# A change to a kernel

A Trainium2 kernel in raw Bass. Each change is traced through the code before it is run; then its result is given, and at the end why.

## The inputs

From the reference program:

~~~python
kernel_name = 'mk_vit_tower_d4_tok_img768_r4_b3973d'
~~~

The reference program's inputs, by name, type and shape:

~~~text
x: float32 [16, 3, 96, 96]
L0_tok_W: float32 [192, 768]
L0_tok_b: float32 [192]
L0_tok_pos: float32 [1, 36, 192]
L0_attn_W_attn: float32 [192, 576]
L0_attn_b_attn: float32 [576]
L0_attn_W_proj: float32 [192, 192]
L0_attn_b_proj: float32 [192]
L0_ffn_router_w: float32 [192, 8]
L0_ffn_router_b: float32 [8]
L0_ffn_w1: float32 [8, 192, 512]
L0_ffn_w2: float32 [8, 192, 512]
L0_ffn_w3: float32 [8, 512, 192]
L1_attn_qkv_w: float32 [576, 192]
L1_attn_proj_w: float32 [192, 192]
L1_attn_proj_b: float32 [192]
L1_ffn_qkv_w: float32 [192, 2304]
L1_ffn_qkv_b: float32 [2304]
L1_ffn_q_norm_w: float32 [64]
L1_ffn_q_norm_b: float32 [64]
L1_ffn_k_norm_w: float32 [64]
L1_ffn_k_norm_b: float32 [64]
L1_ffn_wg_w: float32 [192, 10]
L1_ffn_wg0_w: float32 [192, 2]
L1_ffn_wg1_w: float32 [192, 2]
L1_ffn_proj_w: float32 [768, 192]
L1_ffn_proj_b: float32 [192]
L2_attn_gamma: float32 [192]
L2_attn_beta: float32 [192]
L2_attn_w_qkv: float32 [192, 2304]
L2_attn_w_out: float32 [768, 192]
L2_attn_b_out: float32 [192]
L2_ffn_w_router: float32 [8, 192]
L2_ffn_expert_bias: float32 [8]
L2_ffn_Wg: float32 [8, 384, 192]
L2_ffn_Wu: float32 [8, 384, 192]
L2_ffn_Wd: float32 [8, 192, 384]
L2_ffn_sg: float32 [384, 192]
L2_ffn_su: float32 [384, 192]
L2_ffn_sd: float32 [192, 384]
L3_attn_Wq: float32 [192, 192]
L3_attn_bq: float32 [192]
L3_attn_Wk: float32 [192, 192]
L3_attn_bk: float32 [192]
L3_attn_Wv: float32 [192, 192]
L3_attn_bv: float32 [192]
L3_attn_Wo: float32 [192, 192]
L3_attn_bo: float32 [192]
L3_ffn_router_w: float32 [16, 192]
L3_ffn_w1: float32 [192, 3072]
L3_ffn_w2: float32 [3072, 192]
~~~

## The kernel

This version passes the check below. Parts that the changes do not touch are left out, as marked.

~~~python
from contextlib import ExitStack
import numpy as np
import concourse.bass as bass
from concourse import mybir
# ... lines 5 to 10 stand in the diff
NC_ = 2
CR = (128, C - 128)
CB = (CR[0], CR[1] + 1)
TP = 96
NG = B * N // TP
TAU = 3
HB = 8
HN = HB * N
NB = N // TAU
TOKF = 768 // 128
VW = 64
# ... lines 22 to 28 left out
        self.fq = heads_of_group * dim
        self.fv = heads_of_group * slot
        self.rows = heads_of_group * stride
        self.tm, self.rope, self.qk_norm = token_major, rope, qk_norm
        self.mask, self.gated, self.double_ln = mask, gated, double_ln
        self.v0 = self.ng * 2 * self.fq
        self.width = self.v0 + self.ng * self.fv
        self.vparts = self.ng * self.fv // 384
        self.vpieces = 4 * self.vparts
        self.units = 2 * self.ng
        self.paired = dim == 16
        self.lag = 2 if qk_norm else 1 if token_major else 0
# ... lines 41 to 44 left out
class Moe:
    def __init__(self, name, slots, chunks, up, act, experts, topk, owner, lag):
        self.name, self.slots, self.chunks, self.up, self.act = name, slots, chunks, up, act
        self.experts, self.topk, self.owner, self.lag = experts, topk, owner, lag
# ... lines 49 to 52 left out
        self.units = slots * self.per
        self.width = chunks * 128 * (2 if up else 1)
    def unit(self, u):
        return u // self.per, u // self.chunks % 2, u % self.chunks
    def expert(self, u):
        s, _, ch = self.unit(u)
# ... lines 59 to 61 left out
    def at(self, i):
# ... lines 63 to 65 left out
        half, slot, ch = n // (2 * self.chunks), n // self.chunks % 2, n % self.chunks
        return self.units - 2 * self.per + slot * self.per + half * self.chunks + ch
    def place(self, u):
        return next(i for i in range(self.units) if self.at(i) == u)
# ... lines 70 to 72 left out
        return sum(self.starts_run(v) for v in range(i + 1)) - 1
    def starts_run(self, i):
        u, before = self.at(i), self.at(i - 1) if i else 0
        return i == 0 or (self.expert(u), self.unit(u)[1]) != (self.expert(before), self.unit(before)[1])
A0 = Attn("l0a", 3, 16, 32, N, True, rope=True, mask="causal")
A1 = Attn("l1f", 2, 64, 64, N, True, qk_norm=True, gated=True)
A2 = Attn("l2a", 2, 64, 64, N, False, double_ln=True)
# ... lines 80 to 82 left out
M2 = Moe("l2f", 9, 3, True, ACT.Silu, 8, 2, [e for e in [8, *range(8)] for _ in range(3)], 17)
# ... lines 84 to 86 left out
A0.then, A1.then, A2.then, A3.then = M0, None, M2, M3
# ... lines 88 to 93 left out
AM0 = {m.name: sum(x.weighted(u) for x in MOES[:i] for u in range(x.units)) for i, m in enumerate(MOES)}
SLOTS = [(m, s) for m in MOES for s in range(m.slots)]
RING = 2
PARTS = 9
# ... lines 98 to 103 stand in the diff
LN0 = [2 * i + 2 * sum(1 for k, a in STAGES[:i] if k == "attn" and a.double_ln) for i in range(len(STAGES))]
TAKEN = [2 * sum(1 for k, _ in STAGES[:i] if k == "attn") for i in range(len(STAGES) + 1)]
YN = [sum(1 for k, _ in STAGES[:i] if k != "moe") for i in range(len(STAGES) + 1)]
XV_N = {"l0a": 0, "l1f": 1, "l2a": 2, "l3a": 3}
CONSTS = ["ident", "posb", "bias0", "mh", "rope", "masks", "bias", "gb", "qn", "ebias", "wr0", "wr1", "wr2", "wr3", "sel"]
# ... lines 109 to 114 stand in the diff
    return MS0[m.name] + s
def slot_before(m, s):
# ... lines 117 to 121 left out
    return sum(SLOTS[i][0].per for i in range(n + 1))
def downs_through(n):
    m, s = SLOTS[n]
    return MU0[m.name] + max(m.place(u) for u in range(s * m.per, (s + 1) * m.per)) + 1
def mixed(m, i):
    return AM0[m.name] + sum(m.weighted(m.at(v)) for v in range(i + 1))
def bass_vit_tower(nc, t, out):
# ... lines 129 to 134 stand in the diff
        PSF = PS[:, :, :].rearrange("p b n -> p (b n)")
        OB = PS[:, 6:8, 0:HN // 2]
        def FB(j, part):
            return PS[:, 4 + 2 * j + part, 0:HN]
        def Y(g):
            return PS[0:TP, (2, 2, 3, 0, 0, 1)[g], (g % TAU % 2) * C:(g % TAU % 2 + 1) * C]
# ... lines 141 to 150 stand in the diff
        mv = sb("mv", [TP, NG, 2])
        var = sb("var", [TP, NG])
# ... lines 153 to 155 left out
        nhalf = sb("nhalf", [128, 16])
# ... lines 157 to 160 left out
        bias = sb("bias", [TP, 6, C])
        gb = sb("gb", [128, 4])
        qn = sb("qn", [128, 4])
        qs = sb("qs", [128, 4])
# ... lines 165 to 171 stand in the diff
        wg = sb("wg", [128, NC_, 3 * C])
        wgp = sb("wgp", [64, 3, C])
        RG = [sb(f"RG{r}", [128, NC_, WG_]) for r in range(RING)]
# ... lines 175 to 182 left out
        rl = sb("rl", [128, 4, 16 * 16])
        rs = sb("rs", [128, 8, 16])
        GP = sb("GP", [128, 2, 6, HB])
        GH = sb("GH", [2 * N, 2, 6, HB])
# ... lines 187 to 193 stand in the diff
        CB2 = sb("CB2", [TP, NG, 32], F32R)
        selr = sb("selr", [128, 24], F32R)
        CT = sb("CT", [128, B * N], F32R)
        with ExitStack() as place:
            def sb1(name, shape, dt=F32):
                return place.enter_context(nc.sbuf_tensor(name, shape, dt))
            QB = [sb1(f"QB{r}", [128, HB, 128]) for r in range(2)]
            KS = [sb1(f"KS{r}", [128, HN]) for r in range(2)]
            VS = sb1("VS", [128, HB, 768])
# ... lines 203 to 212 left out
        def weight(m, e, j):
# ... lines 214 to 218 left out
                flat, e = ACC[:, :, :].rearrange("p g f -> p (g f)"), e - 6
            return flat[:, e * B * N + HN * j:e * B * N + HN * (j + 1)]
# ... lines 221 to 226 stand in the diff
        WH.append(sb("WH1", [128, NC_, WG_], F32R))
        WL.append(sb("WL1", [128, NC_, WG_], F32R))
# ... lines 229 to 234 stand in the diff
            "ln_stats", "ln_rstd", "ln_normed", "ln_turned", "xt0_ready", "xt1_ready", "xv0_ready", "xv1_ready",
            "x_high", "x1_high", "x1_low", "x_split",
# ... lines 237 to 242 stand in the diff
            "comb_made", "ct_ready", "ct_sb", "cb_ready", "cb_sb0", "cb_sb1", "f_sb", "ysum_ready",
            "grid_ready", "grid_sb", "grid_s", "grid_e", "grid_o", "grid_turned", "grid_osb",
            "dve_step", "pool_step",
        )}
        in_att = {n: sem("in_att_" + n) for n in ("l0a", "grid", "l1f", "l2a", "l3a")}
# ... lines 248 to 267 left out
        def turned(j, c, lo, hi):
            return PS[lo:hi, 4 + 2 * j + c, 0:HN]
# ... lines 270 to 283 left out
        def tile(ap2, j, tau, width=TP):
            return ap2[:, HN * j + tau:HN * (j + 1):TAU]
        @block.sync
        def _(sp):
            for k in range(TOKF):
# ... lines 289 to 294 stand in the diff
                sp.dma_start(wp[a.name][:, :, :], t["wp_" + a.name]).then_inc(in_att[a.name], 16)
            def up_weights(m, s):
                w, r, before = m.width, s % RING, slot_before(m, s)
                if before is not None:
                    sp.wait_ge(S["gu_hi"], 2 * (before + 1))
                    sp.wait_ge(S["gu_lo"], 2 * (before + 1))
                sp.dma_start(RG[r][:, 0, 0:w], t["gu_" + m.name][s, 0:128]).then_inc(gu_in[r], 16)
                for half in (0, 64):
                    sp.dma_start(RG[r][half:half + 64, 1, 0:w], t["gu_" + m.name][s, 128:C]).then_inc(gu_in[r], 16)
            def down_weights(m, s):
                r, before = s % RING, slot_before(m, s)
                if before is not None:
                    sp.wait_ge(S["dn_hi"], before + 1)
                    sp.wait_ge(S["dn_lo"], before + 1)
                sp.dma_start(RD[r][:, 0:m.chunks * C], t["wd_" + m.name][s]).then_inc(dn_in[r], 16)
# ... lines 310 to 316 left out
            for c in range(NC_):
                sp.dma_start(wg[0:CB[c], c, :], t[f"wg_{c}"]).then_inc(in_att["grid"], 16)
            sp.dma_start(wgp[:, :, :], t["wgp"]).then_inc(in_att["grid"], 16)
# ... lines 320 to 324 left out
            sp.wait_ge(S["y_ready"], 2)
            qkv(A3)
            proj(A3)
            sp.wait_ge(S["gates_made"], 1)
            for hh in range(2):
                for par in range(2):
                    sp.dma_start(GH[N * hh:N * (hh + 1), par], GP[VW * par:VW * par + N, hh]).then_inc(S["gates_in"], 16)
            sp.wait_ge(S["v_ready"], V0["l2a"])
            sp.wait_ge(S["tm_ready"], TM0["l1f"] + A1.units)
# ... lines 334 to 344 left out
            for j in range(2):
                sp.wait_ge(S["h_out"], j + 1)
                sp.dma_start(out.rearrange("b n f -> (b n) f").rearrange("(j p t) f -> j p (t f)", j=2, t=TAU)[j],
                             H[:, TAU * j:TAU * (j + 1), :].rearrange("p t f -> p (t f)")).then_inc(S["out_written"], 16)
            sp.wait_ge(S["out_written"], 32)
        @block.tensor
# ... lines 351 to 357 stand in the diff
                    for c in range(NC_):
                        x = XN[:, TAU * j + tau, c * 128:c * 128 + CR[c]]
                        last = tr(PS[0:CR[c], 4 + 2 * j + c, tau * TP:(tau + 1) * TP], x, cst[0:TP, 0:TP])
                        if moe and c:
                            last = mm(PS[64:128, 5 + 2 * j, tau * TP:(tau + 1) * TP], x, cst[0:TP, 0:TP],
                                      start=True, stop=True)
# ... lines 364 to 370 stand in the diff
            def router(i, e, stage, j):
                wait_xt(stage, j)
                if j == 0:
                    pe.wait_ge(S["x_split"], 2 * MOES.index(STAGES[stage][1]) + 1)
# ... lines 375 to 380 left out
            def moe(m, stage):
                u0, mi = MU0[m.name], MOES.index(m)
                def hidden(u):
# ... lines 384 to 392 left out
                    for k in ((1, 0) if m.up else (0,)):
                        if m.up and u == 0 and k == 0:
                            pe.wait_ge(S["y_taken"], TAKEN[stage])
# ... lines 396 to 427 left out
                def down(i):
                    u = m.at(i)
                    s, j, ch = m.unit(u)
                    I = u0 + i
# ... lines 432 to 437 left out
                    W, hi, lo = DW[s % RING][:, ch], AH[I % PARTS][:, :], AL[I % PARTS][:, :]
# ... lines 439 to 444 left out
                    mm(FB(j, 1), both, lo, start=False, stop=final).then_inc(S["w3_done"], 1)
# ... lines 446 to 476 left out
            def attention(a, stage):
# ... lines 478 to 486 left out
                def token_major(u):
# ... lines 488 to 493 left out
                    if g == 0:
                        wait_xt(stage, j)
                    for tau in range(TAU):
                        for c in range(NC_):
                            last = mm(PSF[0:TP, 1024 + tau * 2 * a.fq:1024 + (tau + 1) * 2 * a.fq],
                                      tile(XT[0:CB[c], c, 0:B * N], j, tau),
# ... lines 500 to 505 stand in the diff
                    if a.tm:
                        pe.wait_ge(S["tm_done"], TM0[a.name] + u + 1)
# ... lines 508 to 512 left out
                    for k in range(2):
# ... lines 514 to 521 left out
                        elif a.paired:
                            wide = VW if k == 0 else a.fq
                            for r in range(2):
                                for c in range(NC_):
                                    off = (2 * g + k) * a.fq
# ... lines 527 to 532 stand in the diff
                                          TX[u % 2][:, (2 * tau + k) * a.fq:(2 * tau + k + 1) * a.fq],
                                          cst[0:TP, 0:TP])
                        else:
                            for c in range(NC_):
                                off = (2 * g + k) * a.fq
                                last = mm(PS[0:a.fq, k, 0:HN].rearrange("f (b n) -> f b n", b=HB), W[0:CB[c], c, off:off + a.fq],
                                          xv_half(c, j, CB[c]), start=(c == 0), stop=(c == NC_ - 1))
                    last.then_inc(S["qk_ready"], 1)
                def values(j, p):
                    pair, part = 4 * j + p // a.vparts, p % a.vparts
# ... lines 543 to 549 stand in the diff
                    last.then_inc(S["v_ready"], 1)
                def scores(u):
                    U = u0 + u
# ... lines 553 to 594 left out
                def output(tiles, groups):
                    for t6 in tiles:
                        for g in groups:
                            last = mm(Y(t6), tile(OT[0:a.fv, g * B * N:(g + 1) * B * N], t6 // TAU, t6 % TAU), P2[:, g, :],
# ... lines 599 to 605 stand in the diff
                for i in range(a.units + lag + 4):
                    if a.tm and i < a.units:
# ... lines 608 to 645 left out
            def grid_attention(stage):
                pe.wait_ge(in_att["grid"], 48)
                for i in range(NG):
# ... lines 649 to 651 left out
                    if ks == 0:
                        wait_xt(stage, j)
# ... lines 654 to 687 left out
            for i, (kind, arg) in enumerate(STAGES):
                if kind == "moe":
                    moe(arg, i)
                elif kind == "attn":
                    attention(arg, i)
                else:
                    grid_attention(i)
# ... lines 695 to 704 stand in the diff
                    xt_copy(copy, 0, j, kind == "grid").then_inc(S["xt0_ready"], 1)
                if kind == "attn":
                    copy(xv_half(0, j, 128).rearrange("k b (m t) -> k t b m", t=TAU),
                         PS[:, 4 + 2 * j, 0:HN].rearrange("k (t b m) -> k t b m", t=TAU, b=HB)).then_inc(S["xv0_ready"], 1)
            def evac_split(k, m, j):
# ... lines 710 to 712 left out
                act.wait_ge(S["ln_turned"], 2 * k + j + 1)
                if j == 0:
                    copy(XT[:, 0, cols], turned(j, 0, 0, 128)).then_inc(S["xt0_ready"], 1)
                copy(XT[0:64, 1, cols], turned(j, 1, 0, 64)).then_inc(S["xt1_ready"], 1)
                if j == 1:
                    act.wait_ge(S["xt0_ready"], XT0_N[k] + 2)
                copy(XH[:, cols], turned(j, 0, 0, 128)).then_inc(S["x_high"], 1)
                copy(X1[:, cols], turned(j, 1, 0, 128)).then_inc(S["x1_high"], 1)
            def up_high(m, s, part):
# ... lines 722 to 726 left out
                activation(WH[r][:, part, 0:m.width], RG[r][:, part, 0:m.width], ACT.Copy).then_inc(S["gu_hi"], 1)
            def down_high(m, s):
# ... lines 729 to 732 left out
                activation(DW[r][:, 0:m.chunks, 0:C], RD[r][:, 0:m.chunks * C].rearrange("p (k f) -> p k f", f=C),
                           ACT.Copy).then_inc(S["dn_hi"], 1)
            def moe(m, k):
                u0, mi = MU0[m.name], MOES.index(m)
                def gate(u):
# ... lines 738 to 743 left out
                    else:
                        if u >= 12 * m.rings:
                            act.wait_ge(S["ah_lo"], u0 + m.place(u - 12 * m.rings) + 1)
                        activation(af(m, u), PS[:, m.bank + u % 2, 0:HN], m.act).then_inc(S["a_ready"], 1)
                def high(i):
# ... lines 749 to 755 left out
                    activation(AH[I % PARTS][:, :], af(m, u), ACT.Copy).then_inc(S["ah_hi"], 1)
                def weights_turned():
                    act.wait_ge(S["ct_ready"], mi + 1)
                    e2 = 2 * m.experts
                    activation(CT[0:e2, :].rearrange("p (j n) -> p j n", j=2), PS[0:e2, 4:7:2, 0:HN],
                               ACT.Copy).then_inc(S["ct_sb"], 1)
                def spread(e):
                    act.wait_ge(S["cb_ready"], 16 * mi + 2 * e + 1)
                    activation(weight(m, e, 0), PS[:, 6, 0:HN], ACT.Copy).then_inc(cb_sb[0], 1)
# ... lines 765 to 795 left out
            def router_squares(i, w):
# ... lines 797 to 801 left out
                activation(x, x, ACT.Square, scale=4.0).then_inc(S["r_square"], 1)
                act.wait_ge(S["r_square"], n + 2)
                activation(x, x, ACT.Square).then_inc(S["r_exp"], 1)
            def router_exp(i, w, rows):
                act.wait_ge(S["r_shift"], i + 1)
                activation(rl[0:rows, 1, 0:w], rl[0:rows, 0, 0:w], ACT.Exp).then_inc(S["r_exp"], 1)
            def attention(a, stage):
                u0 = UNIT0[a.name]
                def keys(u):
# ... lines 811 to 831 left out
                    elif a.qk_norm:
                        activation(o, i, ACT.Identity, bias=qn[:, 3:4], scale=qn[:, 2:3]).then_inc(S["k_sb"], 1)
                    else:
                        activation(o, i, ACT.Copy).then_inc(S["k_sb"], 1)
                def queries(u):
# ... lines 837 to 841 left out
                    for h in range(a.hg):
# ... lines 843 to 845 left out
                        else:
                            rows = VW + a.fq
                            o = QB[u % 2][0:rows, 0:HB // 2, h * N:(h + 1) * N].rearrange("f i (m t) -> f t i m", t=TAU)
                            last = activation(o, PS[0:rows, 0, 0:HN // 2].rearrange("f (t i m) -> f t i m", t=TAU, m=NB), ACT.Copy,
                                              scale=mh[0:rows, h:h + 1])
                    last.then_inc(S["q_sb"], 1)
                def vals(j, p):
                    act.wait_ge(S["v_ready"], V0[a.name] + j * a.vpieces + p + 1)
                    o = 384 * (p % a.vparts)
                    activation(VS[:, 4 * j + p // a.vparts, o:o + 384], PS[:, 4 + 2 * j + p % 2, 0:384],
                               ACT.Copy).then_inc(S["v_sb"], 1)
# ... lines 857 to 861 left out
                def probs_turned(u):
# ... lines 863 to 867 left out
                    activation(view(PT[u % 2][:, :]), view(PS[:, 4, :]), ACT.Copy).then_inc(S["pt_sb"], 1)
                def outs(u):
# ... lines 870 to 873 left out
                    activation(OT[0:a.fv, o:o + HN].rearrange("f (i r n) -> f r i n", i=4, r=2),
                               OB[0:a.fv, :, :].rearrange("f r (i n) -> f r i n", i=4), ACT.Copy).then_inc(S["o_sb"], 1)
                def square(u):
                    n = u + 1
                    act.wait_ge(S["tm_ready"], TM0[a.name] + n)
                    if u >= 1:
                        act.wait_ge(S["tm_sum"], u)
                    activation(T2[:, :], PSF[0:TP, 1024:1024 + TAU * 256], ACT.Square).then_inc(S["tm_square"], 1)
                    act.wait_ge(S["qk_ready"], u0 + u - 1)
                    activation(TX[u % 2][:, :], PSF[0:TP, 1024:1024 + TAU * 256], ACT.Copy).then_inc(S["tm_taken"], 1)
                lag = a.lag
                for i in range(a.units + lag + 4):
                    if a.qk_norm and i < a.units:
                        square(i)
# ... lines 888 to 894 stand in the diff
                    for p in pieces(a, i):
                        vals(1, p)
# ... lines 897 to 901 left out
                        exps(i - lag - 1)
                    if 0 <= i - lag - 3 < a.units:
# ... lines 904 to 909 stand in the diff
                        down_high(a.then, 0)
                    if a is A0 and i == 7:
                        activation(selr[:, :], sel[:, 0:24], ACT.Copy)
# ... lines 913 to 917 left out
            def exponential(j):
                act.wait_ge(S["grid_s"], j + 1)
                e = sg1[:, 1, 0:108]
                activation(e, e, ACT.Exp, scale=0.25).then_inc(S["grid_e"], 1)
            def grid_attention(stage):
                for i in range(0, NG):
# ... lines 924 to 926 left out
                    activation(GQ[:, i * 576:(i + 1) * 576].rearrange("p (n w) -> p n w", n=2),
                               PS[0:TP, 2 * (i % 2):2 * (i % 2) + 2, 0:288], ACT.Copy).then_inc(S["grid_sb"], 1)
                    if i == NG - 2:
                        exponential(0)
                for j in range(2):
                    for g in range(TAU * j, TAU * (j + 1)):
                        act.wait_ge(S["grid_turned"], g + 1)
                        activation(GT[:, 3 * g * TP:3 * (g + 1) * TP], PS[0:64, 4 + g % 2, 0:3 * TP],
                                   ACT.Copy).then_inc(S["grid_osb"], 1)
# ... lines 936 to 940 left out
            for i, (kind, arg) in enumerate(STAGES):
                if kind == "moe":
                    moe(arg, i)
                    continue
# ... lines 945 to 951 stand in the diff
                    continue
                grid_attention(i)
        @block.vector
        def _(dve):
# ... lines 956 to 961 left out
            def statistics(n, src, j):
# ... lines 963 to 969 left out
                V.tensor_scalar(var[:, TAU * j:TAU * (j + 1)], mv[:, TAU * j:TAU * (j + 1), 1], EPS, None,
                                ALU.add).then_inc(S["ln_stats"], 1)
            def normalised(n, src, j):
                dve.wait_ge(S["ln_rstd"], n + 1)
                for g in range(TAU * j, TAU * (j + 1)):
                    last = V.tensor_scalar(XN[:, g, 0:C], src[:, g, 0:C], mv[:, g, 0:1], rstd[:, g:g + 1],
                                           ALU.subtract, ALU.mult)
# ... lines 977 to 989 stand in the diff
                kind, a = STAGES[k]
                double = kind == "attn" and a.double_ln
# ... lines 992 to 1005 left out
            def rotate(a, u):
# ... lines 1007 to 1018 left out
                V.tensor_tensor(TX[u % 2][:, 0:2 * TAU * VW].rearrange("p (n x) -> p n x", x=VW)[:, :, 0:a.fq],
                                T2[:, f2:2 * f2].rearrange("p (n x) -> p n x", x=a.fq),
                                t2.rearrange("p (n x) -> p n x", x=a.fq), ALU.add).then_inc(S["tm_done"], 1)
# ... lines 1022 to 1028 left out
            def second_half_in(k):
                kind, a = STAGES[k]
                if kind != "moe":
                    evac_xt(k, kind, a, 0)
                layer_norm(k, 1)
                if a is A0:
# ... lines 1035 to 1040 stand in the diff
                V.tensor_tensor(WL[r][:, part, 0:m.width], RG[r][:, part, 0:m.width],
                                WH[r][:, part, 0:m.width].bitcast(F32), ALU.subtract).then_inc(S["gu_lo"], 1)
            def down_low(m, s):
# ... lines 1044 to 1047 left out
                V.tensor_tensor(W[:, :, C:256], raw[:, :, 128:C], W[:, :, 128:C].bitcast(F32),
                                ALU.subtract).then_inc(S["dn_lo"], 1)
            def split_x(m, j):
                mi, cols = MOES.index(m), slice(HN * j, HN * (j + 1))
                dve.wait_ge(S["x_high"], 2 * mi + j + 1)
                V.tensor_tensor(XL[:, cols], turned(j, 0, 0, 128), XH[:, cols].bitcast(F32),
                                ALU.subtract).then_inc(S["x_split"], 1)
                dve.wait_ge(S["x1_high"], 2 * mi + j + 1)
                V.tensor_tensor(X1[64:128, cols], turned(j, 1, 64, 128), X1[64:128, cols].bitcast(F32),
                                ALU.subtract).then_inc(S["x1_low"], 1)
# ... lines 1058 to 1136 left out
            def router_scaled(m, view):
# ... lines 1138 to 1142 left out
                V.tensor_tensor(CB2[:, :, e:2 * e], c, CB2[:, :, 0:e].bitcast(F32),
                                ALU.subtract).then_inc(S["comb_made"], 1)
            def centre(n):
                c, g = n // A1.ng, n % A1.ng
                if n == 0:
                    dve.wait_ge(in_att["l1f"], 48)
# ... lines 1149 to 1156 left out
            def moe(m, k):
                u0, mi = MU0[m.name], MOES.index(m)
                def product(u):
                    U = u0 + u
                    dve.wait_ge(S["sg_ready"], SG0[m.name] + u + 1)
                    if u >= 12 * m.rings:
                        dve.wait_ge(S["ah_lo"], u0 + m.place(u - 12 * m.rings) + 1)
                    V.tensor_tensor(af(m, u), SG[u % 2][:, :], PS[:, 2 + u % 2, 0:HN], ALU.mult).then_inc(S["a_ready"], 1)
                def weigh(i):
# ... lines 1166 to 1168 left out
                    V.tensor_tensor(af(m, u), af(m, u), PS[:, m.run(i) % 2, 0:HN], ALU.mult).then_inc(S["am_ready"], 1)
                def low(i):
                    u, I = m.at(i), u0 + i
                    dve.wait_ge(S["ah_hi"], I + 1)
                    V.tensor_tensor(AL[I % PARTS][:, :], af(m, u), AH[I % PARTS][:, :].bitcast(F32),
                                    ALU.subtract).then_inc(S["ah_lo"], 1)
# ... lines 1175 to 1177 left out
                def second_half_split():
                    dve.wait_ge(S["ln_turned"], 2 * k + 2)
                    V.tensor_copy(XT[:, 0, HN:], turned(1, 0, 0, 128)).then_inc(S["xt0_ready"], 1)
                    split_x(m, 1)
                for u in range(m.units + m.lag):
                    if m.up and u < m.units:
                        product(u)
                    if u == 1:
                        second_half_split()
                    if u == 3:
                        view = router_shift(m)
                    if u == 4 and m is not M0:
                        router_half(m, view)
                    if u == (4 if m is M0 else 5):
# ... lines 1192 to 1216 left out
            def stream(k, j):
                kind, a = STAGES[k - 1] if k else ("patch", None)
# ... lines 1219 to 1226 left out
                elif kind == "moe":
                    dve.wait_ge(S["ysum_ready"], 2 * MOES.index(a) + j + 1)
                    g, pair, third = TAU * j, PS[0:TP, 4 + 2 * j, 0:2 * C], PS[0:TP, 5 + 2 * j, 0:C]
# ... lines 1230 to 1280 left out
            def attention(a, stage):
                u0 = UNIT0[a.name]
                def normalised_heads(u):
# ... lines 1284 to 1286 left out
                    V.tensor_tensor(tx, tx, ssq[:, 2, :].unsqueeze(2).to_broadcast([TP, 12, 64]),
                                    ALU.mult).then_inc(S["tm_done"], 1)
                def mean_square(u):
                    dve.wait_ge(S["tm_square"], u + 1)
                    link(V.tensor_reduce(ssq[:, 0, :], T2[:, :].rearrange("p (h d) -> p h d", d=64), X, ALU.add))
                    V.tensor_scalar(ssq[:, 1, :], ssq[:, 0, :], 1.0 / 64, EPS, ALU.mult, ALU.add).then_inc(S["tm_sum"], 1)
# ... lines 1293 to 1306 left out
                def shift(u):
# ... lines 1308 to 1319 left out
                    V.tensor_tensor(e, s, mx.unsqueeze(2).to_broadcast([a.rows, HB, N]),
                                    ALU.subtract).then_inc(S["s_taken"], 1)
                def norm(u):
# ... lines 1323 to 1328 left out
                    if a.gated:
# ... lines 1330 to 1332 left out
                        pairs = inv.rearrange("p (i r) -> p r i", r=2)
# ... lines 1334 to 1338 left out
                    V.tensor_tensor(PN[u % 2][0:a.rows, :, 0:N], e, inv.unsqueeze(2).to_broadcast([a.rows, HB, N]),
                                    ALU.mult).then_inc(S["p_sb"], 1)
                lag = a.lag
                for i in range(a.units + lag + 4):
# ... lines 1343 to 1357 left out
                        up_low(a.then, 0, i - 5)
                    if a.then and i == 7:
# ... lines 1360 to 1365 stand in the diff
                    dve.wait_ge(S["grid_sb"], 3 * j + 3)
                    prod, q, k = grid_product(j)
                    link(V.tensor_tensor(prod.rearrange("p (q k f) -> p q k f", q=3, k=3), q, k, ALU.mult))
# ... lines 1369 to 1374 left out
                    V.tensor_tensor(e3, s3, mx.unsqueeze(3).to_broadcast([TP, 3, 12, 3]),
                                    ALU.subtract).then_inc(S["grid_s"], 1)
# ... lines 1377 to 1391 left out
                                link(last)
                    last.then_inc(S["grid_o"], 1)
# ... lines 1394 to 1399 stand in the diff
            for i, (kind, arg) in enumerate(STAGES):
                if i == 0 or STAGES[i - 1][0] != "attn":
# ... lines 1402 to 1412 left out
        def _(pool):
# ... lines 1414 to 1433 left out
            for i, (kind, arg) in enumerate(STAGES):
                double, moe = kind == "attn" and arg.double_ln, kind == "moe"
                if arg is A0 or arg is A1:
                    pads(arg)
                for j in range(2):
                    for second in range(2 if double else 1):
                        pool.wait_ge(S["ln_stats"], n + 1)
                        r = rstd[:, TAU * j:TAU * (j + 1)]
                        G.tensor_tensor(r, var[:, TAU * j:TAU * (j + 1)], nhalf[0:TP, 0:TAU], ALU.pow).then_inc(S["ln_rstd"], 1)
# ... lines 1443 to 1447 left out
                if kind != "moe":
                    pool.wait_ge(S["ln_normed"], 2 * i + 2)
                    G.tensor_tensor(H[:, :, :], H[:, :, :], bias[:, 1 + y, :].unsqueeze(1).to_broadcast([TP, NG, C]),
                                    ALU.add).then_inc(S["bias_added"], 1)
                    y += 1
                elif arg.up:
                    mi, u0 = MOES.index(arg), MU0[arg.name]
                    for n_ in range(arg.units):
# ... lines 1456 to 1461 left out
                        G.tensor_tensor(af(arg, u), af(arg, u), weight(arg, e, j), ALU.mult).then_inc(S["am_ready"], 1)
                if kind == "attn" and arg.qk_norm:
                    for u in range(arg.units):
                        pool.wait_ge(S["tm_sum"], u + 1)
                        G.tensor_tensor(ssq[:, 2, :], ssq[:, 1, :], nhalf[0:TP, 0:12], ALU.pow).then_inc(S["tm_rstd"], 1)
def layouts(a):
# ... lines 1468 to 1472 left out
    def chunks(w, b=None):
        o = z(128, NC_, w.shape[1])
        for c in range(NC_):
            o[0:CR[c], c] = w[128 * c:128 * c + CR[c]]
        if b is not None:
            o[CR[1], 1] = b
        return o
    def attn(at, wq, wk, wv, wo, bq, bk, bv):
# ... lines 1481 to 1509 left out
    def moe(m, gate, up, down):
# ... lines 1511 to 1519 left out
    t["wr2"] = chunks(a["L2_ffn_w_router"].T)
    t["wr3"] = chunks(a["L3_ffn_router_w"].T)
    t["bias0"] = np.broadcast_to(a["L0_tok_b"], (TP, C))
# ... lines 1523 to 1529 stand in the diff
    t["ident"] = np.eye(128, dtype=f)
    sel = z(128, 24 + 64)
    for k in range(16):
# ... lines 1533 to 1567 left out
~~~

## The check

Each version is built for the chip and then run in the instruction-level simulator with its race detector on. The run must end, and the outputs must be finite and agree with the reference within bounds. A version can fail by a data race, a semaphore race, a deadlock, NaN or inf, wrong values, a read of memory that it has not written, or a refusal by the build. The simulator fills memory that was never written with NaN and refuses most reads of bytes that still belong to an earlier tile.

## Change 1, to the kernel above

~~~diff
--- before.py
+++ after.py
@@ -5,6 +5,7 @@
 ALU = mybir.AluOpType
 ACT = mybir.ActivationFunctionType
 F32 = mybir.dt.float32
+F32R = mybir.dt.float32r
 BF16 = mybir.dt.bfloat16
 X = mybir.AxisListType.X
 B, N, C = 16, 36, 192
@@ -98,6 +99,7 @@
 WG_ = 1024
 GRP = 14
 STAGES = [("attn", A0), ("moe", M0), ("grid", None), ("attn", A1), ("attn", A2), ("moe", M2), ("attn", A3), ("moe", M3)]
+XT1_N = [2 * sum(1 for k, a in STAGES[:i] if a is not A2) for i in range(len(STAGES))]
 XT0_N = [2 * sum(1 for k, a in STAGES[:i] if k != "attn" or a.tm) for i in range(len(STAGES))]
 PADDED = [A0, A1, A3]
 ROUTER = {"l0f": (0, 8), "l2f": (2, 8), "l3f": (3, 16)}
@@ -109,6 +111,9 @@
 def pieces(a, i):
     n = 4 if a.tm else 3
     return range(a.vpieces * (i - 1) // n, a.vpieces * i // n) if 1 <= i <= n else ()
+W2 = [(0, 1536, 2304), (1, 1536, 2304), (0, 0, 768), (1, 0, 768), (0, 768, 1536), (1, 768, 1536)]
+def w2_needed(col):
+    return next(2 * (i // 2 + 1) for i, (_, lo, hi) in enumerate(W2) if lo <= col < hi)
 def second_half(stage, a):
     return {A0: 3, A1: 4, A2: 6, A3: 3}[a]
 def slot_index(m, s):
@@ -129,6 +134,9 @@
     with ExitStack() as ctx:
         def sb(name, shape, dt=F32):
             return ctx.enter_context(nc.sbuf_tensor(name, shape, dt))
+        def over(name, shape):
+            with ExitStack() as place:
+                return place.enter_context(nc.sbuf_tensor(name, shape, F32R))
         def sem(name):
             return ctx.enter_context(nc.semaphore(name))
         PS = ctx.enter_context(nc.psum_tensor("PS", [128, 8, 512], F32))
@@ -141,10 +149,12 @@
         H = sb("H", [TP, NG, C])
         XN = sb("XN", [TP, NG, 256])
         XT = sb("XT", [128, NC_, B * N])
+        W2H = over("W2H", [128, NC_, A2.width])
         ACC = sb("ACC", [128, NG, C])
         BIG = sb("BIG", [128, TOKF * B * N])
         OT = sb("OT", [128, 6 * B * N])
         WTOK = OT[:, 0:TOKF * C].rearrange("p (k f) -> p k f", k=TOKF)
+        X2H = over("X2H", [128, NC_, B * VW])
         MIX = sb("MIX", [128, NC_ * B * VW])
         XV = MIX[:, :].rearrange("k (c n) -> k c n", c=NC_)
         st = sb("st", [TP, NG, 6])
@@ -165,7 +175,9 @@
         ebias = sb("ebias", [TP, 8])
         sel = sb("sel", [128, 24 + 64])
         wr = [sb(f"wr{i}", [128, NC_, e]) for i, e in enumerate((8, GRP, 8, 16))]
-        wqkv = {a.name: sb("wqkv_" + a.name, [128, NC_, a.width]) for a in (A0, A1)}
+        wqkv = {"l0a": sb("wqkv_l0a", [128, NC_, A0.width])}
+        W2L = over("W2L", [128, NC_, A2.width])
+        wqkv["l1f"] = sb("wqkv_l1f", [128, NC_, A1.width])
         wp = {a.name: sb("wp_" + a.name, [a.fv, a.ng, C]) for a in (A0, A1, A2)}
         wqkv["l3a"], wp["l3a"] = wqkv["l0a"], wp["l0a"]
         wqkv["l2a"] = wqkv["l1f"]
@@ -187,7 +199,6 @@
         maxp = sb("maxp", [TP, NG])
         top8 = sb("top8", [TP, NG, 8])
         sg1 = sb("sg1", [TP, 3, 216])
-        F32R = mybir.dt.float32r
         WH = [sb("WH0", [128, NC_, WG_], F32R)]
         WL = [sb("WL0", [128, NC_, WG_], F32R)]
         DW = [sb("DW0", [128, 4, 2 * C], F32R)]
@@ -221,6 +232,20 @@
         def picks(m, e):
             c = e if m.experts == 8 else 8 + e
             return selr[:, c:c + 1].to_broadcast([128, 128])
+        def w2_high(c, lo, hi):
+            return W2H[:, c, lo:hi]
+        def w2_low(c, lo, hi):
+            return W2L[:, c, lo:hi]
+        def x2(part, j):
+            x = (X2H[:, 0, :], XVL[:, :], X2H[:, 1, :])[part]
+            return x if j is None else x.rearrange("k (b n) -> k b n", b=B)[:, HB * j:HB * (j + 1), 0:N]
+        def x2_full(c, j):
+            x = XT[:, 0, HN * j:HN * (j + 1)] if c == 0 else rl[:, :, :].rearrange("p k e -> p (k e)")[:, HN * j:HN * (j + 1)]
+            return x.rearrange("k (b n) -> k b n", b=HB)
+        def by_time(x):
+            return x.rearrange("k b (m t) -> k t b m", t=TAU)
+        def turned_by_time(j, c, lo, hi):
+            return turned(j, c, lo, hi).rearrange("k (t b m) -> k t b m", t=TAU, b=HB)
         XH = sb("XH", [128, B * N], F32R)
         XL = sb("XL", [128, B * N], F32R)
         X1 = sb("X1", [128, B * N], F32R)
@@ -229,6 +254,7 @@
         DW.append(sb("DW1", [128, 4, 2 * C], F32R))
         AH = [sb(f"AH{r}", [128, HN], F32R) for r in range(PARTS)]
         AL = [sb(f"AL{r}", [128, HN], F32R) for r in range(PARTS)]
+        XVL = sb("XVL", [128, B * VW], F32R)
         S = {n: sem(n) for n in (
             "in_first", "in_const", "gu_in0", "gu_in1", "dn_in0", "dn_in1", "out_written", "h_out",
             "centred", "patch_summed", "pads",
@@ -237,6 +263,7 @@
             "tm_ready", "tm_square", "tm_taken", "tm_sum", "tm_rstd", "tm_done", "qk_ready", "q_sb", "k_sb", "v_ready", "v_sb",
             "s_ready", "s_taken", "e_ready", "p_sb", "pt_ready", "pt_sb", "o_ready", "o_sb", "y_ready",
             "bias_added", "y_taken", "qk_pads",
+            "w2_hi", "w2_lo", "x2_made", "x2_hi",
             "logits", "gates_made", "gates_in", "r_shift", "r_tanh", "r_half", "r_square", "r_exp",
             "g_ready", "sg_ready", "a_ready", "am_ready", "ah_hi", "ah_lo", "w3_done",
             "gu_hi", "gu_lo", "dn_hi", "dn_lo",
@@ -289,6 +316,11 @@
                 sp.dma_start(WTOK[:, k, :], t["wtok"][:, k, :]).then_inc(in_patch[k], 16)
                 sp.dma_start(BIG[:, k * B * N:(k + 1) * B * N], t["patch"][:, k, :]).then_inc(in_patch[k], 16)
             def qkv(a):
+                if a is A2:
+                    sp.dma_start(wqkv[a.name][:, 0, :], t["wqkv_l2a_0"]).then_inc(in_att[a.name], 16)
+                    for half in (0, 64):
+                        sp.dma_start(wqkv[a.name][half:half + 64, 1, :], t["wqkv_l2a_1"][0:64]).then_inc(in_att[a.name], 16)
+                    return
                 for c in range(NC_):
                     sp.dma_start(wqkv[a.name][0:CB[c], c, :], t[f"wqkv_{a.name}_{c}"]).then_inc(in_att[a.name], 16)
             def proj(a):
@@ -351,7 +383,7 @@
         def _(pe):
             mm, tr = nc.tensor.matmul, nc.tensor.transpose
             def turn(k, j):
-                moe = STAGES[k][0] == "moe"
+                moe = STAGES[k][0] == "moe" or STAGES[k][1] is A2
                 for tau in range(TAU):
                     if tau == 0:
                         pe.wait_ge(S["ln_normed"], 2 * k + j + 1)
@@ -364,7 +396,7 @@
                 last.then_inc(S["ln_turned"], 1)
             def wait_xt(k, j):
                 pe.wait_ge(S["xt0_ready"], XT0_N[k] + j + 1)
-                pe.wait_ge(S["xt1_ready"], 2 * k + j + 1)
+                pe.wait_ge(S["xt1_ready"], XT1_N[k] + j + 1)
             def wait_xv(a, j):
                 pe.wait_ge(S["xv0_ready"], 2 * XV_N[a.name] + j + 1)
                 pe.wait_ge(S["xv1_ready"], 2 * XV_N[a.name] + j + 1)
@@ -500,6 +532,10 @@
                                       W[0:CB[c], c, g * 2 * a.fq:(g + 1) * 2 * a.fq],
                                       start=(c == 0), stop=(c == NC_ - 1))
                     last.then_inc(S["tm_ready"], 1)
+                def split_products(o, pairs):
+                    for n, (w, x) in enumerate(pairs):
+                        last = mm(o, w, x, start=(n == 0), stop=(n == len(pairs) - 1))
+                    return last
                 def qk(u):
                     g, j = a.unit(u)
                     U = u0 + u
@@ -527,6 +563,13 @@
                                     last = mm(PS[VW * r:VW * r + wide, k, 0:HN // 2].rearrange("f (b n) -> f b n", n=N),
                                               W[0:CB[c], c, off:off + wide], xv_half(c, j, CB[c])[:, r:HB:2, :],
                                               start=(c == 0), stop=(c == NC_ - 1))
+                        elif a is A2:
+                            o = (2 * g + k) * a.fq
+                            pe.wait_ge(S["w2_lo"], w2_needed(o))
+                            last = split_products(PS[:, k, 0:HN].rearrange("f (b n) -> f b n", b=HB), [
+                                (w2_high(0, o, o + a.fq), x2(0, j)), (w2_high(0, o, o + a.fq), x2(1, j)),
+                                (w2_low(0, o, o + a.fq), x2(0, j)), (w2_high(1, o, o + a.fq), x2(2, j)),
+                                (w2_low(1, o, o + a.fq), x2(2, j))])
                         elif a.tm:
                             for tau in range(TAU):
                                 last = tr(PS[0:a.fq, k, tau * TP:(tau + 1) * TP],
@@ -543,7 +586,15 @@
                     wait_xv(a, j)
                     if p >= 2:
                         pe.wait_ge(S["v_sb"], V0[a.name] + j * a.vpieces + p - 1)
-                    for c in range(NC_):
+                    if a is A2:
+                        lo, rows = a.v0 + 384 * part, slice(2 * pair * VW, 2 * (pair + 1) * VW)
+                        hi = lo + 384
+                        pe.wait_ge(S["w2_lo"], w2_needed(lo))
+                        last = split_products(PS[:, 4 + 2 * j + p % 2, 0:384], [
+                            (x2(0, None)[:, rows], w2_high(0, lo, hi)), (x2(1, None)[:, rows], w2_high(0, lo, hi)),
+                            (x2(0, None)[:, rows], w2_low(0, lo, hi)), (x2(2, None)[:, rows], w2_high(1, lo, hi)),
+                            (x2(2, None)[:, rows], w2_low(1, lo, hi))])
+                    for c in range(0 if a is A2 else NC_):
                         last = mm(PS[:, 4 + 2 * j + p % 2, 0:384], XV[0:CB[c], c, 2 * pair * VW:2 * (pair + 1) * VW],
                                   W[0:CB[c], c, a.v0 + 384 * part:a.v0 + 384 * (part + 1)],
                                   start=(c == 0), stop=(c == NC_ - 1))
@@ -599,7 +650,7 @@
                                       start=(g == 0 and t6 % TAU != 1), stop=(g == a.ng - 1), skip_group_check=True)
                     return last
                 lag = a.lag
-                pe.wait_ge(in_att[a.name], 48)
+                pe.wait_ge(in_att[a.name], 64 if a is A2 else 48)
                 pe.wait_ge(S["in_const"], 16 * (len(consts) - FIRST))
                 if a.gated:
                     pe.wait_ge(S["centred"], 1)
@@ -695,10 +746,18 @@
         @block.scalar
         def _(act):
             activation = nc.scalar.activation
+            def x2_high(k, j):
+                for c in range(NC_):
+                    act.wait_ge(S["x2_made"], 2 * j + c + 1)
+                    activation(x2(2 * c, j), x2_full(c, j), ACT.Copy).then_inc(S["x2_hi"], 1)
+            def w2_split(n):
+                if n == 0:
+                    act.wait_ge(in_att["l2a"], 64)
+                    act.wait_ge(S["tm_sum"], A1.units)
+                c, lo, hi = W2[n]
+                activation(w2_high(c, lo, hi), wqkv["l2a"][:, c, lo:hi], ACT.Copy).then_inc(S["w2_hi"], 1)
             def evac_xt(k, kind, a, j):
                 def copy(o, i):
-                    if kind == "attn" and a.double_ln:
-                        return activation(o, i, ACT.Identity, bias=gb[:, 2:3], scale=gb[:, 0:1])
                     return activation(o, i, ACT.Copy)
                 act.wait_ge(S["ln_turned"], 2 * k + j + 1)
                 if kind != "attn" or a.tm:
@@ -888,7 +947,10 @@
                     if i == 0:
                         for p in range(a.vpieces):
                             if p == second_half(stage, a):
-                                evac_xt(stage, "attn", a, 1)
+                                if a is A2:
+                                    x2_high(stage, 1)
+                                else:
+                                    evac_xt(stage, "attn", a, 1)
                             vals(0, p)
                             if a.gated and p == 7:
                                 router_exp(1, HB * GRP, 128)
@@ -904,6 +966,9 @@
                         probs_turned(i - lag - 3)
                     if 0 <= i - lag - 4 < a.units:
                         outs(i - lag - 4)
+                    if a is A1 and i >= a.units + lag + 1:
+                        for n in range(2):
+                            w2_split(2 * (i - a.units - lag - 1) + n)
                     if a.then and 4 <= i < 6:
                         up_high(a.then, 0, i - 4)
                     if a.then and i == 6:
@@ -945,7 +1010,10 @@
                 y += 1
                 if arg is A3:
                     clear_pairs()
-                evac_xt(i, kind, arg, 0)
+                if arg is A2:
+                    x2_high(i, 0)
+                else:
+                    evac_xt(i, kind, arg, 0)
                 if kind == "attn":
                     act.wait_ge(S["in_const"], 16 * (len(consts) - FIRST))
                     attention(arg, i)
@@ -977,13 +1045,23 @@
                 return last
             def evac_xt(k, kind, a, j):
                 def copy(o, i):
-                    if kind == "attn" and a.double_ln:
-                        return V.tensor_scalar(o, i, gb[0:64, 1:2], gb[0:64, 3:4], ALU.mult, ALU.add)
                     return V.tensor_copy(o, i)
+                if a is A2:
+                    dve.wait_ge(S["ln_turned"], 2 * k + j + 1)
+                    for c in range(NC_):
+                        V.tensor_scalar(by_time(x2_full(c, j)), turned_by_time(j, c, 0, 128), gb[:, c:c + 1],
+                                        gb[:, 2 + c:3 + c], ALU.mult, ALU.add).then_inc(S["x2_made"], 1)
+                    for c in range(NC_):
+                        dve.wait_ge(S["x2_made"], 2 * j + c + 1)
+                        dve.wait_ge(S["x2_hi"], 2 * j + c + 1)
+                        rows = slice(64 * c, 128)
+                        V.tensor_tensor(x2(1 + c, j)[rows], x2_full(c, j)[rows], x2(2 * c, j)[rows].bitcast(F32),
+                                        ALU.subtract).then_inc(S[f"xv{c}_ready"], 1)
+                    return
                 dve.wait_ge(S["ln_turned"], 2 * k + j + 1)
                 xt_copy(copy, 1, j, kind == "grid").then_inc(S["xt1_ready"], 1)
                 if kind == "attn":
-                    dve.wait_ge(S["xt1_ready"], 2 * k + j + 1)
+                    dve.wait_ge(S["xt1_ready"], XT1_N[k] + j + 1)
                     V.tensor_copy(xv_half(1, j, CB[1]), XT[0:CB[1], 1, HN * j:HN * (j + 1)].rearrange("k (b n) -> k b n", b=HB)
                                   ).then_inc(S["xv1_ready"], 1)
             def layer_norm(k, j, parts=(0, 1, 2)):
@@ -1035,6 +1113,11 @@
                     first_rotation(a)
                 if kind != "moe":
                     evac_xt(k, kind, a, 1)
+            def w2_split(n):
+                dve.wait_ge(S["w2_hi"], n + 1)
+                c, lo, hi = W2[n]
+                V.tensor_tensor(w2_low(c, lo, hi), wqkv["l2a"][:, c, lo:hi], w2_high(c, lo, hi).bitcast(F32),
+                                ALU.subtract).then_inc(S["w2_lo"], 1)
             def up_low(m, s, part):
                 r = s % RING
                 dve.wait_ge(S["gu_hi"], 2 * slot_index(m, s) + part + 1)
@@ -1360,6 +1443,12 @@
                         down_low(a.then, 0)
                     if 0 <= i - a.first_out - 1 < 3:
                         layer_norm(stage + 1, 0, (i - a.first_out - 1,))
+                    if a is A1 and i >= a.units + lag + 2:
+                        for n in range(2):
+                            w2_split(2 * (i - a.units - lag - 2) + n)
+                    if a is A2 and i == 0:
+                        for n in range(4, 6):
+                            w2_split(n)
             def grid_attention():
                 qkv = GQ.rearrange("p (j k f) -> p j k f", j=2, k=3)
                 for j in range(2):
@@ -1394,6 +1483,7 @@
                     dve.wait_ge(S["grid_o"], j + 1)
             V.memset(CT[:, :].bitcast(F32), 0.0)
             V.memset(CB2[:, :, :].bitcast(F32), 0.0)
+            V.memset(XVL[:, :].bitcast(F32), 0.0)
             V.memset(MIX[:, :], 0.0)
             link(V.memset(XT[64:65, 1, :], 1.0))
             dve.wait_ge(S["in_first"], 16 * FIRST)
@@ -1523,7 +1613,9 @@
     t["bias"] = np.broadcast_to(np.stack([a[n] for n in (
         "L0_attn_b_proj", "L1_attn_proj_b", "L1_ffn_proj_b", "L2_attn_b_out", "L3_attn_bo")]), (TP, 5, C))
     t["posb"] = np.broadcast_to(a["L0_tok_pos"].reshape(1, NB, TAU, C), (HB, NB, TAU, C)).reshape(TP, TAU, C)
-    t["gb"] = np.concatenate([chunks(a[n][:, None])[:, :, 0] for n in ("L2_attn_gamma", "L2_attn_beta")], axis=1)
+    gb = np.concatenate([chunks(a[n][:, None])[:, :, 0] for n in ("L2_attn_gamma", "L2_attn_beta")], axis=1)
+    gb[64:, 1::2] = gb[0:64, 1::2]
+    t["gb"] = gb
     t["qn"] = np.stack([np.concatenate([a["L1_ffn_" + n]] * 2) for n in
                         ("q_norm_w", "q_norm_b", "k_norm_w", "k_norm_b")], axis=1)
     t["ebias"] = np.broadcast_to(a["L2_ffn_expert_bias"], (TP, 8))
~~~

### Trace

1. The hunks in order.
- `F32R` moves to module level.
- `XT1_N` counts `xt1_ready` without A2.
- `W2` and `w2_needed` cut A2's 2304 weight columns into six pieces.
- `over` allocates and releases, so that the next tensor shares the bytes: `W2H` before ACC/BIG, `X2H` before MIX, `W2L` before `wqkv_l1f`.
- New helpers `x2`, `x2_full` (XT chunk 0 and `rl`), `by_time`; new tensor `XVL`; new semaphores `w2_hi`, `w2_lo`, `x2_made`, `x2_hi`.
- SP loads l2a with the second chunk duplicated at partitions 0 and 64.
- PE: `turn` duplicates chunk 1 for A2; `qk` and `values` use five F32R products; the wait becomes 64.
- ACT: `x2_high`, `w2_split`. DVE: affine and low parts, `w2_split`, XVL memset.
- Host: `gb` is duplicated into rows 64 and up.

2. Overlay sizes. A2 has fq = fv = 2*64 = 128, and `W2` starts the values at 1536, so ng = 6 and the width is 1536 + 768 = 2304. `W2H` takes 2*2304*4 = 18432 bytes per partition. ACC is 6*192*4 = 4608 and BIG 6*576*4 = 13824, together 18432, an exact cover. `X2H` is 2*1024*4 = 8192, the same as MIX. `W2L` equals `wqkv_l1f`, which has A1's equal width. No overlay spills into OT or past the weight buffer.

3. `W2L` over `wqkv["l2a"]`: does the subtraction destroy an input? `wqkv["l2a"] = wqkv["l1f"]`, so out and in0 have identical addresses, element for element. ACT reads the raw piece first and increments `w2_hi`; DVE does `dve.wait_ge(S["w2_hi"], n + 1)` before overwriting it. The inputs start in quadrant 0, so the Vector quadrant warning does not arise.

4. Weight split order. `range(a.units + lag + 4)` ends at units+lag+3. ACT runs n = 0,1 at units+lag+1, 2,3 next, 4,5 last. DVE runs 0,1 at units+lag+2, 2,3 at units+lag+3, then 4,5 in A2 at i = 0. All six are produced. `w2_needed(1536)` = 2, `w2_needed(0)` = 4, `w2_needed(768)` = 6. The last query/key column block starts at 11*128 = 1408, which needs 6. Each `w2_lo` follows its `w2_hi`, so PE's single wait also covers `W2H`.

5. Can the split hang? ACT waits `in_att["l2a"]` for 64: three qkv DMAs and one proj DMA make 4*16. SP's visible waits before its later loads are `v_ready` at V0["l2a"] and A1's `tm_ready`, both finished earlier in A1. The exact place of `qkv(A2)` is left out. DVE waits on `w2_hi` only from units+lag+2, by when the last norm index, units-1, is past. No printed edge turns back.

6. Does `W2H` overwrite live ACC or BIG bytes? ACT waits `tm_sum` at A1.units, which orders DVE's reads of T2, wherever T2 lies. The last keys and queries have been taken before i = units+lag+1, so PE's TX reads are finished too. What aliases BIG inside A1 is left out. ACC serves `weight`; M2's `af` writes follow PE products issued after A2's matmuls. Matmuls start and complete in program order, as the Trainium skill says under TensorE, so the semaphores of those later products cover PE's `W2H` reads.

7. `turn` for A2 gives bank 5+2j rows 0 to 63 by transpose and 64 to 127 by `mm(PS[64:128, 5 + 2 * j, ...]`. DVE then reads `turned_by_time(j, c, 0, 128)`: all 128 rows are written for both c. The two halves are different quadrants, and this mm is a complete single product. `gb` columns are gamma0, gamma1, beta0, beta1; `gb[64:, 1::2]` fills columns 1 and 3, matching `gb[:, c]` and `gb[:, 2+c]`.

8. Activation trip j = 0. DVE writes `x2_full(0,0)` and `(1,0)`, `x2_made` 1, 2. ACT waits 1 and 2, writes X2H chunks 0 and 1, `x2_hi` 1, 2. DVE waits both, writes XVL, then rows 64:128 of X2H chunk 1 in place; starts are 0/0 and 64/64. For j = 1 the values are 3 and 4. Counts match.

9. The j = 1 cycle: DVE waits `x2_hi` 3, which ACT gives at p = 6 after `vals(0, 0..5)`. Those need PE's `values(0, p)`, which needs xv at j = 0 and `w2_lo` >= 2, both done earlier. DVE's wait does not block them. Closed.

10. PSUM reuse: `values(0,0)` writes bank 4 after `wait_xv(a, 0)`. Both xv increments now come from DVE after its reads of banks 4 and 5, the second only after `x2_made` 2. ACT no longer reads the turned activations from these banks for A2. Bank conflict closed.

11. `xv0_ready` now has DVE increments between ACT's in A1 and A3. A1 ends at 4, DVE gives 5 and 6. DVE waits A2's `ln_turned`, PE having met A1's xv waits before that turn, and A3's increments follow A2's output. The increments cannot exchange places.

12. `xt1_ready`: bases are A0 0, M0 2, grid 4, A1 6, M2 8, A3 10. A2 returns before incrementing, and both printed readers use `XT1_N`. `XT0_N` already excluded A2, which is not `tm`. A reader in left-out lines cannot be checked.

13. `rl` as scratch: `HN*j` up to 576 of its 1024 columns. A1's router on ACT and DVE is past. DVE's M2 router writes come after DVE has waited `x2_hi` 4, so ACT has read them. XT chunk 0's next writer follows A2 likewise.

14. Pads. `x2(0, None)` reads all 64 columns per image, the writes cover 0:N. `V.memset(MIX[:, :], 0.0)` covers X2H and the new XVL memset covers `XVL`, so no unwritten read. XVL is 4096 bytes at offset 3*2304 + 2*8192 + 6144 + 2*10368 = 50176 of the region that also holds QB and VS. The printed QB, KS and VS end at 35072; the rest is left out, so overlap and total space cannot be formed.

15. Arithmetic. Chunk 1 of x2 holds [high; low] and both weight halves repeat, so `w2_high(1)` gives high*(high+low) and `w2_low(1)` the low weight times both. Chunk 0 drops only low*low. The bias row 64 is no longer loaded for l2a: does A2 have a qkv bias? If a bias existed the values would be wrong.

16. Operands: both sides of each product are F32R, outputs are 288 or 384 fp32 columns within one bank, and every F32R matmul operand is written through F32R tensors apart from memset zeros, as CT is bitcast.

17. No printed line shows a fault. The riskiest new access is ACT's `W2H` write over ACC and BIG, closed as far as printed by `act.wait_ge(S["tm_sum"], A1.units)`. The remaining doubts are hidden aliases, the space behind XVL, and the dropped bias row. The forecast is a pass.

Verdict before the run: it passes the check (chance of passing: 73 in 100).

### Result

The version read memory that it had not written, or went out of bounds.

~~~text
RuntimeError: Attempt to read data for sbuf tensor X2H (id: 13) accessed memory that's potentially conflicting with
  - MIX (line 136, 
~~~

## Trying a fix

The message says that a read of `X2H` met bytes belonging to `MIX`; it is cut after "(line 136,", before the instruction. `over` puts both names on the same 8192 bytes. `V.memset(MIX[:, :], 0.0)` writes them as `MIX`, and for A2 only columns 0:N of each 64-column image are rewritten as `X2H`. `values` reads all columns through `x2(0, None)[:, rows]`, so columns 36 to 63 are still `MIX`. The added `X2H = over(...)` set this off; step 14 accepted zeros under the other name. A repair can clear those columns as `X2H` after A1's matmuls; they must then be written again as `MIX` before A3 reads `XV`, or the slip returns reversed. DVE's waits on `ln_turned` give both places. `XVL` lies behind shared scratch, so a left-out tensor likely could own its early zeros; its pads are cleared too.

~~~diff
--- before.py
+++ after.py
@@ -1049,4 +1049,7 @@
                 if a is A2:
                     dve.wait_ge(S["ln_turned"], 2 * k + j + 1)
+                    if j == 0:
+                        for part in range(3):
+                            V.memset(x2(part, None).rearrange("k (b n) -> k b n", b=B)[:, :, N:VW].bitcast(F32), 0.0)
                     for c in range(NC_):
                         V.tensor_scalar(by_time(x2_full(c, j)), turned_by_time(j, c, 0, 128), gb[:, c:c + 1],
@@ -1060,4 +1063,7 @@
                     return
                 dve.wait_ge(S["ln_turned"], 2 * k + j + 1)
+                if a is A3 and j == 0:
+                    for c in range(NC_):
+                        V.memset(XV[:, c, :].rearrange("k (b n) -> k b n", b=B)[:, :, N:VW], 0.0)
                 xt_copy(copy, 1, j, kind == "grid").then_inc(S["xt1_ready"], 1)
                 if kind == "attn":
~~~

Every column that `values` reads for A2 is now written under its own name, and A3 gets its `MIX` zeros back. PE's earlier reads precede `ln_turned`, and its next reads follow DVE's later `xv0_ready` or `xv1_ready` increments. No semaphore count or space total changes. The remaining risks are a left-out user of these pads, an alias on `XVL`, ACC or BIG, and a value error that the read fault hid. A pass is more likely than not. Chance of passing: 66 in 100.

The patched version passed the check.

The run confirms that the refused read is gone and that values still agree with the reference; the patched version was not run on a chip. By the printed lines the patch only quiets the check: it writes zeros where zeros or finite data already stand. It gives up no part of the change, only adding memsets to DVE. The `XVL` clear guessed at left-out lines, and neither it nor the A3 hunk was tested alone.

## Why change 1 failed

The rule, read from the message together with the check's last sentence, is that most reads under one tensor's name may not meet bytes that another tensor wrote last. Before the change `values` read these images through `XV`, a view of `MIX`, so the zeros of `V.memset(MIX[:, :], 0.0)` counted as its own.

On a chip the bytes have no owner. The gaps hold the memset's zeros, or finite data if a left-out line reuses `MIX`, so by the printed code only the checker objects; no chip run shows it.

The trace in hindsight. Step 14 failed. It found the right read, "`x2(0, None)` reads all 64 columns per image, the writes cover 0:N", then closed it with "`V.memset(MIX[:, :], 0.0)` covers X2H". It assumed that equal addresses suffice, while the check refuses bytes of an earlier tile. Step 2 had already noted the shared bytes but checked only sizes.

Step 14 also accepted `XVL`'s early memset as a full answer while leaving its overlap open. Its sums stand: offset 50176 against 35072 printed bytes for QB, KS and VS. That shows no overlap with those three and says nothing of the left-out tensors. The patched version clears those pads again in A2, so its pass does not settle whether the early memset alone would do.

Step 17 ranked the ACC and BIG overlay as riskiest, although A2's printed reads of `W2H` stay within pieces written under that name; the printed reads and writes of `X2H` were where to look. Its "No printed line shows a fault" is false as well, since the full-width read and the partial writes of `X2H` are both printed. Step 15's dropped bias row is no fault: the patched version drops it too and meets the reference.

To carry over. When a tensor is laid over another's bytes, compare each read's full extent, padding included, with what was written under that same name; a memset through the other name does not count for this checker. If bytes, padding included, are then written under the new name, the old name needs its own rewrite of them before it next reads them.
